# A change to a kernel

A Trainium2 kernel in raw Bass. Each change is traced through the code before it is run; then its result is given, and at the end why.

## The kernel

This version passes the check below. Parts that the changes do not touch are left out, as marked.

~~~python
from contextlib import ExitStack
import concourse.bass as bass
from concourse import mybir
ALU = mybir.AluOpType
ACT = mybir.ActivationFunctionType
AX_X = mybir.AxisListType.X
F32 = mybir.dt.float32
BF16 = mybir.dt.bfloat16
U32 = mybir.dt.uint32
P = 128
D = 128
EPS = 1e-5
TWO_ONES = 1.0 + 0x3F80 / 2.0 ** 23
def wait(eng, sem, value):
    if isinstance(value, int):
        if value > 0:
            eng.wait_ge(sem, value)
    else:
        eng.wait_ge(sem, value)
# ... lines 20 to 43 left out
def attention_phase(nc, ctx, sems, psum, x_in, x_all, w, consts, NB):
    C = x_in.shape[1] // P
    T = x_in.shape[1]
# ... lines 47 to 57 left out
    def sb(name, shape, dt=F32):
        return ctx.enter_context(nc.sbuf_tensor(name, shape, dt))
    def sem(name):
        return ctx.enter_context(nc.semaphore(name))
    q_stack = [sb(f"q_stack{i}", [P, NP, T], BF16) for i in range(2)]
    k_stack = [sb(f"k_stack{i}", [P, NP, T], BF16) for i in range(2)]
    v_pad = [sb(f"v_pad{i}", [P, C, H, 32]) for i in range(2)]
    probs = sb("probs", [P, 2 * 4 * C, T])
    RING = 3
    q_parts = sb("q_parts", [P, 3, T], BF16)
    k_parts = sb("k_parts", [P, 3, T], BF16)
    q_rest = sb("q_rest", [P, T])
    k_rest = sb("k_rest", [P, T])
    neg_max = [sb(f"neg_max{i}", [P, C, 4, 2]) for i in range(2)]
    max_parts = sb("max_parts", [P, C, 2, MROWS, 4], BF16)
    max_rows = sb("max_rows", [MROWS * 8, T], BF16)
# ... lines 74 to 86 left out
    znT = sb("znT", [P, T])
    outT = [sb(f"outT{i}", [P, T]) for i in range(2)]
    rowsum_inv = sb("rowsum_inv", [P, C * 4 * 2])
    o_nat = sb("o_nat", [P, C, 2, 8, HD])
    oT = sb("oT", [P, T])
# ... lines 92 to 101 left out
    yT = sb("yT", [P, T], BF16)
# ... lines 103 to 105 left out
    score_ps = psum[0:2]
    st_ps = psum[2:4]
    acc = psum[4]
    misc = psum[5]
    misc_bf = misc[:, 0:T // 2].bitcast(BF16)
# ... lines 111 to 118 left out
    def live(i, off):
        return not isinstance(i, int) or 0 <= i + off < NB
# ... lines 121 to 128 left out
    def tensor(pe, i, par, extra=None, steps=range(32)):
        def score_max(p, c):
# ... lines 131 to 137 left out
            for h in (1, 0):
                rows = slice(64 * h, 64 * h + KROWS)
                mm = nc.tensor.matmul(score_ps[c % 2][:, h, :], q_stack[bpar][rows, j, c * P:(c + 1) * P],
                                      k_stack[bpar][rows, j, :], start=True, stop=True)
            mm.then_inc(s["max_ps"], 1)
# ... lines 143 to 152 left out
        def prob_v(slot, half):
# ... lines 154 to 165 left out
            cols = slice(half * (T // 2), (half + 1) * (T // 2))
            for g in range(4):
                mm = nc.tensor.matmul(acc[32 * g:32 * g + 32, cols], v_pad[bpar][:, kc, 4 * a + g, :],
# ... lines 169 to 171 left out
            if half == 1:
                mm.then_inc(s["pv_done"], 1)
        def transpose4(src, ident, out, n, done):
            for c in range(C):
                mm = nc.tensor.transpose(out[0:n, c * P:(c + 1) * P], src(c), ident)
            mm.then_inc(done, 1)
# ... lines 178 to 187 left out
        def tokens(n, src, weight, chunks, done):
            for c in chunks:
                mm = nc.tensor.matmul(misc[:, c * D:(c + 1) * D], src[:, c * P:(c + 1) * P], weight[:, :],
                                      start=True, stop=True)
            if C - 1 in chunks:
                mm.then_inc(done, 1)
        def features(n, half):
            cols = slice(half * (T // 2), (half + 1) * (T // 2))
            mm = nc.tensor.matmul(bank_of(n, i)[:, cols], w[n][:, :], znT[:, cols], start=True, stop=True)
            if half == 1:
                mm.then_inc(s[n + "_ps"], 1)
# ... lines 199 to 333 left out
    def vector(dve, i, par, extra=None, steps=range(32)):
        def divide(u, b):
# ... lines 336 to 343 left out
            nc.vector.tensor_tensor(
                o_nat[:, :, u], o[:, :, 0:HD].rearrange("p (c g) d -> p c g d", c=C),
                rowsum_inv[:, :].rearrange("p (c g) -> p c g", c=C).unsqueeze(3).to_broadcast([P, C, 8, HD]),
                ALU.mult).then_inc(s["o_nat_ready"], 1)
        def split_max(half, b):
# ... lines 349 to 354 left out
            nc.vector.tensor_tensor(max_parts[:, :, :, 1], m, max_parts[:, :, :, 0], ALU.subtract)\
                .then_inc(s["max_split"], 1)
        def behind(u):
            q = s["quant_step"]
            b = i - 2
            if u == 0 and live(i, -2):
                wait(dve, q, 9 * b + 5)
                nc.vector.tensor_scalar(y_absmax[:, :], y_absmax[:, :], 464.0, 464.0, ALU.max, ALU.subtract)\
# ... lines 363 to 377 left out
            if u == 10 and live(i, -1):
# ... lines 379 to 381 left out
                nc.vector.tensor_tensor(att[:, :, :].rearrange("p c d -> p (c d)"), misc[:, :],
                                        z_res[:, :, :].rearrange("p c d -> p (c d)"), ALU.add)\
# ... lines 384 to 406 left out
            if u == 26 and live(i, -1):
                wait(dve, q, 9 * b + 2)
                nc.vector.tensor_tensor(y_sum[:, :], y_scaled[:, :], y_grid[:, :], ALU.add).then_inc(q, 1)
            if u == 27 and live(i, 1):
                split_max(0, i + 1)
            if u == 28 and live(i, -1):
                wait(dve, q, 9 * b + 3)
                wait(dve, s["yT_ps"], b)
                nc.vector.tensor_tensor(y_q[:, :, :].rearrange("p c d -> p (c d)"), y_sum[:, :], y_grid[:, :],
                                        ALU.subtract).then_inc(q, 1)
            if u == 30 and live(i, -1):
                nc.vector.tensor_reduce(y_absmax[:, :], y_scaled[:, :].rearrange("p (c d) -> p c d", c=C), AX_X,
# ... lines 419 to 425 left out
        for p in range(NP):
            j, b = (p + LEAD) % NP, (i if p < NP - LEAD else i + 1)
            for c in range(C):
                if C * p + c not in steps:
                    continue
                if live(b, 0):
# ... lines 432 to 434 left out
                    nc.vector.tensor_reduce(neg_max[j // 4][:, c, j % 4, :], score_ps[c % 2][:, :, :], AX_X, ALU.max,
# ... lines 436 to 443 left out
    def per_token(x):
        return x.unsqueeze(2).to_broadcast([P, C, D])
    PARTS = ("z_res", "zn", "x1", "f_b", "y", "split", "x2")
    def pool(gp, i, par, extra=None, parts=PARTS):
        TT, TS = nc.gpsimd.tensor_tensor, nc.gpsimd.tensor_scalar
# ... lines 449 to 453 left out
        def split(n, parts, rest):
            b = i + 2
            wait_apart(gp, s[n + "_hi"], 2 * (b + 1), past_wait)
            TT(rest[:, :], rest[:, :], parts[:, 0, :], ALU.subtract).then_inc(s[n + "_lo"], 1)
# ... lines 458 to 460 left out
            TT(parts[:, 2, :], rest[:, :], parts[:, 1, :], ALU.subtract).then_inc(s[n + "_lo"], 1)
        if "z_res" in parts and live(i, -1):
# ... lines 463 to 465 left out
            TT(z_res[:, :, :], x_of(b), per_token(mean_rs[:, b, 0, :]), ALU.subtract).then_inc(q, 1)
# ... lines 467 to 469 left out
            TT(z_res[:, :, :], z_res[:, :, :], consts["b_proj"][:, :].unsqueeze(1).to_broadcast([P, C, D]),
               ALU.add).then_inc(q, 1)
        if extra:
            extra()
        if "zn" in parts and live(i, 2):
# ... lines 475 to 477 left out
            TS(t(0), mv_a[:, :, 1], EPS, None, ALU.add).then_inc(q, 1)
# ... lines 479 to 486 left out
            TS(t(3), t(2), EPS, None, ALU.add).then_inc(q, 1)
# ... lines 488 to 492 left out
            TT(centred[:, :, :], x_of(b), per_token(mean_rs[:, b, 0, :]), ALU.subtract).then_inc(q, 1)
# ... lines 494 to 496 left out
        if "x1" in parts and live(i, -1):
# ... lines 498 to 500 left out
            TS(t(0), mv_b[:, :, 1], EPS, None, ALU.add).then_inc(q, 1)
# ... lines 502 to 506 left out
            for c in range(C):
                TS(att_c[:, c, :], att[:, c, :], tiny[:, 2, c:c + 1], tiny[:, 1, c:c + 1], ALU.add, ALU.mult)\
                    .then_inc(q, 1)
            wait_apart(gp, q, at0 + 7, past_wait)
            TT(x_of(b), x_of(b), att_c[:, :, :], ALU.add).then_inc(q, 1)
        if "f_b" in parts and live(i, -2):
# ... lines 513 to 515 left out
            TT(f_b[:, :, :], f_bf[:, :, :], consts["ffn_bias"][:, :].unsqueeze(1).to_broadcast([P, C, D]), ALU.add)\
                .then_inc(s["ffn_biased"], 1)
        if "y" in parts and live(i, -1):
# ... lines 519 to 521 left out
            TS(t(0), mv_c[:, :, 1], EPS, None, ALU.add).then_inc(q, 1)
            TT(att_c[:, :, :], x_of(b), per_token(mv_c[:, :, 0]), ALU.subtract).then_inc(q, 1)
# ... lines 524 to 535 left out
        if "x2" in parts and live(i, -2):
# ... lines 537 to 542 left out
            TT(f_c[:, :, :], f_b[:, :, :], per_token(tiny_bf[:, 0, :]), ALU.subtract).then_inc(q, 1)
            TS(tiny_bf[:, 2, :], tiny_bf[:, 1, :], EPS, None, ALU.add).then_inc(q, 1)
# ... lines 545 to 549 left out
            TT(t(7), t(6), poison[:, :], ALU.add).then_inc(q, 1)
# ... lines 551 to 553 left out
            TT(x_of(b), x_of(b), f_c[:, :, :], ALU.add).then_inc(q, 2)
# ... lines 555 to 604 left out
def hawk_moe_phase(nc, ctx, sems, psum, x_all, slots, padded, acc_y, spare, ahead, w, consts, out, NB, T):
    C = T // P
    E = consts["rev"].shape[2]
    CAPACITY = 100
    TAPS = 4
    assert NB * C <= 256
    def sb(name, shape, dt=F32):
        return ctx.enter_context(nc.sbuf_tensor(name, shape, dt))
    two = lambda n: slots[:, n:n + 2, :]
    one = lambda n: slots[:, n, :]
    grown, h, gh = (two(n) for n in (0, 2, 4))
    xn2, t, h4, y, xn2T, h4T = (one(n) for n in range(6, 12))
    conv, gate_g = (two(12), two(14)), (two(16), two(18))
    tan_f, inp, alpha, beta = (two(n) for n in (20, 22, 24, 26))
    zx = (one(28), one(29))
    xn = one(30)
    xT_pad = spare[:, 0:T + TAPS - 1]
    xT = xT_pad[:, TAPS - 1:]
    xc_pad = padded[:, 0:T + TAPS - 1]
    stats = {n: (sb(f"bn_{n}", [P, C, 6]), sb(f"mv_{n}", [P, C, 2])) for n in ("t", "x3", "y")}
    h_sum = sb("h_sum", [P, C])
    EARLY = NB - 2
    bn_x2 = [sb(f"bn_x2_{k}", [P, C, 6]) for k in range(2)]
    mv_x2 = ahead[:, 0:NB * C * 2].rearrange("p (b c s) -> p b c s", b=NB, c=C)
    rs_x2 = ahead[:, NB * C * 2:NB * C * 6].rearrange("p (n b c) -> p n b c", n=4, b=NB)
    rs = {n: sb(f"rs_{n}", [P, 3, C]) for n in ("h", "t", "x3", "y")}
    top = sb("top", [P, 8, C])
    exps = sb("exps", [P, C, E])
    shifted = sb("shifted", [P, C, E])
    ranked = sb("ranked", [P, C, E])
    placed = sb("placed", [P, C, E])
# ... lines 636 to 649 stand in the diff
    def live(i, off):
        return not isinstance(i, int) or 0 <= i + off < NB
    PAIR0 = [("forget", -1, s["tanf_ready"], 2, 2), ("xc", 0, s["conv_init"], 2, 2), ("gate", 0, s["gate_ready"], 1, 1)]
    PAIR1 = [("inp", -1, s["inp_tanh"], 2, 2), ("mg", -2, s["mg_ready"], 1, 1), ("mx", -2, s["grown_ready"], 1, 1)]
    BANK_T = [("xT", 0, s["xT_ready"], 1, 1), ("xn2T", -2, s["xn2T_ready"], 1, 1), ("h4T", -3, s["h4T_ready"], 1, 1)]
    BANK_Y = [("y", -4, s["y_ready"], 1, 1), ("shrink", -3, s["t_ready"], 1, 1)]
    def x2_stats(dve, b):
        wait(dve, sems["x2_step"], 10 * (b + 1))
        raw_stats(nc, bn_x2[b % 2], lambda c: x_all[:, b, c * D:(c + 1) * D], s["stat_x2_raw"], C)
        wait(dve, s["stat_x2_raw"], C * (b + 1))
        for c in range(C):
            nc.vector.bn_aggr(mv_x2[:, b, c, :], bn_x2[b % 2][:, c, :]).then_inc(s["stat_x2"], 1)
    def root_x(gp, b):
        wait_apart(gp, s["stat_x2"], C * (b + 1), past_wait)
        nc.gpsimd.tensor_tensor(rs_x2[:, 2, b, :], mv_x2[:, b, :, 1], consts["pow"][:, 0, :], ALU.pow)\
            .then_inc(s["root_x"], 1)
    def roots_z(gp, b):
        TT, TS = nc.gpsimd.tensor_tensor, nc.gpsimd.tensor_scalar
        q, at = s["rs_x2_step"], 4 * b
        wait_apart(gp, s["stat_x2"], C * (b + 1), past_wait)
        TS(rs_x2[:, 0, b, :], mv_x2[:, b, :, 1], EPS, None, ALU.add).then_inc(q, 1)
        TT(rs_x2[:, 3, b, :], mv_x2[:, b, :, 0], consts["pow"][:, 2, :], ALU.mult).then_inc(q, 1)
        wait_apart(gp, q, at + 2, past_wait)
        TT(rs_x2[:, 1, b, :], rs_x2[:, 0, b, :], consts["pow"][:, 0, :], ALU.pow).then_inc(q, 1)
        wait_apart(gp, q, at + 3, past_wait)
        TT(rs_x2[:, 3, b, :], rs_x2[:, 3, b, :], rs_x2[:, 1, b, :], ALU.mult).then_inc(q, 1)
    def normed_x(gp, b):
        TT = nc.gpsimd.tensor_tensor
        per_token = lambda x: x.unsqueeze(2).to_broadcast([P, C, D])
# ... lines 679 to 681 left out
        TT(rows(xn), rows(x_all[:, b, :]), per_token(mv_x2[:, b, :, 0]), ALU.subtract).then_inc(s["xn_step"], 1)
# ... lines 683 to 687 left out
    def tensor(pe, i, par, between=None, drain=False):
        def transpose4(src, done):
            for c in range(C):
                mm = nc.tensor.transpose(bank_t[:, c * P:(c + 1) * P], src[:, c * P:(c + 1) * P],
                                         consts["ident"][:, :])
            mm.then_inc(done, 1)
        def two_chunks(dst, weight, first, src, done):
            K = len(src)
            for n in range(2):
                for k in range(K):
                    mm = nc.tensor.matmul(dst[:, n, :], weight[:, k, (first + n) * P:(first + n + 1) * P], src[k],
                                          start=(k == 0), stop=(k == K - 1))
            mm.then_inc(done, 1)
        def natural(dst, src, weight, done):
            for c in range(C):
                for k in range(2):
                    mm = nc.tensor.matmul(dst[:, c * D:(c + 1) * D], src[:, k, c * P:(c + 1) * P], weight[:, k, :],
                                          start=(k == 0), stop=(k == 1))
            mm.then_inc(done, 1)
        def forget_or_inp(name, dst, uses, first, b):
            cv = conv[(par + 1) & 1]
            wait(pe, s["conv_init"], 2 * (b + 1))
            wait(pe, s["conv_step"], (TAPS - 1) * (b + 1))
            bank_free(pe, i, live, uses, name)
            two_chunks(dst, w["gates"], first, [cv[:, k, :] for k in range(2)], s[name + "_ps"])
        def routed(i, free=None):
            if live(i, -4):
                b = i - 4
                wait(pe, s["h4T_ready"], b + 1)
                wait(pe, s["top_step"], 2 * b)
# ... lines 718 to 733 stand in the diff
            if live(i, -1):
                forget_or_inp("forget", pair0, PAIR0, 0, i - 1)
        def wout(i):
            if live(i, -2):
                b = i - 2
                wait(pe, s["xh_ready"], b)
                for k in range(2):
                    wait(pe, s["gh_ready"], 2 * b + k + 1)
                    for c in range(C):
# ... lines 743 to 756 stand in the diff
                wait(pe, s["xn_ready"], i + 1)
                if free:
                    wait(pe, *free)
                else:
                    bank_free(pe, i, live, BANK_T, "xT")
                transpose4(xn, s["xT_ps"])
        def gate_in(i):
            if live(i, -1):
                forget_or_inp("inp", pair1, PAIR1, 2, i - 1)
        def xn2_t(i, free=None):
            if live(i, -2):
                b = i - 2
                wait(pe, s["xn2_ready"], b + 1)
                if free:
                    wait(pe, *free)
                else:
                    bank_free(pe, i, live, BANK_T, "xn2T")
                transpose4(xn2, s["xn2T_ps"])
        def convolved(i, free=None):
            if live(i, 0):
                wait(pe, s["xT_ready"], i + 1)
                if free:
                    wait(pe, *free)
                else:
                    bank_free(pe, i, live, PAIR0, "xc")
                for tap in range(TAPS):
                    nc.tensor.matmul(pair0[:, 0, :], w["in_tap"][:, tap, :], xT_pad[:, tap:tap + T],
                                     start=(tap == 0), stop=(tap == TAPS - 1))
                nc.tensor.matmul(pair0[:, 1, :], w["in"][:, 0, 3 * P:4 * P], xT, start=True, stop=True)\
                    .then_inc(s["xc_ps"], 1)
        def cumulated(i):
            if live(i, -4):
                b = i - 4
                wait(pe, s["route_step"], 5 * b + 3)
                wait(pe, s["count_step"], 2 * b)
                wait(pe, s["place_step"], 3 * b)
# ... lines 793 to 799 stand in the diff
                nc.tensor.matmul(cum_ps, consts["ones"][:, :], counts[:, :].unsqueeze(1).to_broadcast([P, C, E]),
                                 start=False, stop=True, skip_group_check=True).then_inc(s["cum_ready"], 1)
        def grow_gate(i, free=None):
            if live(i, -2):
                b = i - 2
                wait(pe, s["xn2T_ready"], b + 1)
                if free:
                    wait(pe, *free)
                else:
                    bank_free(pe, i, live, PAIR1, "mg")
                two_chunks(pair1, w["grow"], 0, [xn2T], s["mg_ps"])
        def gate(i, free=None):
            if live(i, 0):
                if free:
                    wait(pe, *free)
                else:
                    bank_free(pe, i, live, PAIR0, "gate")
                two_chunks(pair0, w["in"], 0, [xT], s["gate_ps"])
        def h4_t(i, free=None):
            if live(i, -3):
                b = i - 3
                wait(pe, s["h4_ready"], C * (b + 1))
                if free:
                    wait(pe, *free)
                else:
                    bank_free(pe, i, live, BANK_T, "h4T")
                transpose4(h4, s["h4T_ps"])
        def grow_mul(i, free=None):
            if live(i, -2):
                if free:
                    wait(pe, *free)
                else:
                    bank_free(pe, i, live, PAIR1, "mx")
                two_chunks(pair1, w["grow"], 2, [xn2T], s["mx_ps"])
        if drain:
            routed(NB)
            forget(NB)
            cumulated(NB)
            gate_in(NB)
            wout(NB)
            shrink(NB)
            xn2_t(NB)
            wout(NB + 1)
            grow_gate(NB)
            grow_mul(NB)
            xn2_t(NB + 1, (s["xn2T_ready"], NB - 1))
            shrink(NB + 1, (s["t_ready"], NB - 2))
            grow_gate(NB + 1)
# ... lines 848 to 854 stand in the diff
            h4_t(NB + 2)
            cumulated(NB + 2)
            routed(NB + 3, (s["y_ready"], NB - 1))
            cumulated(NB + 3)
        else:
            routed(i)
            forget(i)
            point(between, i, "forget")
            wout(i)
            shrink(i)
            x_t(i)
            gate_in(i)
            point(between, i, "inp")
            xn2_t(i)
            convolved(i)
            point(between, i, "conv")
            cumulated(i)
            grow_gate(i)
            gate(i)
            point(between, i, "gate")
            h4_t(i)
            grow_mul(i)
    def scalar(act, i, par, between=None, drain=False):
        A = nc.scalar.activation
        def route_exps(i):
            if live(i, -4):
                b = i - 4
                wait(act, s["top_step"], 2 * (b + 1))
                wait(act, s["route_step"], 5 * b)
                A(exps[:, :, :], shifted[:, :, :], ACT.Exp).then_inc(s["exps_ready"], 1)
        def decay(i):
            if live(i, -1):
# ... lines 887 to 889 left out
                for n in range(2):
                    A(tan_f[:, n, :], pair0[:, n, :], ACT.Tanh, bias=consts["b_half"][:, n:n + 1], scale=0.5)\
# ... lines 892 to 914 left out
        def x_t(i):
            if live(i, 0):
                wait(act, s["xT_ps"], i + 1)
                wait(act, s["gate_ps"], i)
                A(xT, bank_t[:, :], ACT.Copy, scale=consts["gamma1"][:, 0:1]).then_inc(s["xT_ready"], 1)
# ... lines 920 to 929 left out
        def gate_in(i):
            if live(i, -1):
                b = i - 1
                wait(act, s["inp_ps"], b + 1)
                for n in range(2):
                    A(inp[:, n, :], pair1[:, n, :], ACT.Tanh, bias=consts["b_half"][:, 2 + n:3 + n], scale=0.5)\
                        .then_inc(s["inp_tanh"], 1)
        def xn2_t(i):
            if live(i, -2):
# ... lines 939 to 941 left out
                A(xn2T, bank_t[:, :], ACT.Copy, scale=consts["gamma2"][:, 0:1]).then_inc(s["xn2T_ready"], 1)
        def convolved(i):
            par = i % 2
            if live(i, 0):
                wait(act, s["xc_ps"], i + 1)
                wait(act, s["conv_step"], (TAPS - 1) * i)
                A(xc_pad[:, TAPS - 1:], pair0[:, 1, :], ACT.Copy).then_inc(s["xc_copied"], 1)
                wait(act, s["inp_ps"], i - 1)
                wait(act, s["u_ready"], i - 1)
                A(conv[par][:, 1, :], pair0[:, 1, :], ACT.Identity, bias=consts["conv_b"][:, 1:2],
                  scale=consts["conv_w"][:, 1, TAPS - 1:TAPS]).then_inc(s["conv_init"], 1)
                A(conv[par][:, 0, :], pair0[:, 0, :], ACT.Identity, bias=consts["conv_b"][:, 0:1])\
                    .then_inc(s["conv_init"], 1)
        def grow_gelu(i):
            if live(i, -2):
# ... lines 957 to 959 left out
                A(grown, pair1[:, :, :], ACT.Gelu).then_inc(s["mg_ready"], 1)
        def h4_t(i):
            if live(i, -3):
                b = i - 3
                wait(act, s["h4T_ps"], b + 1)
                wait(act, s["y_ps"], b)
                A(h4T, bank_t[:, :], ACT.Copy).then_inc(s["h4T_ready"], 1)
        def gate(i):
            par = i % 2
            if live(i, 0):
                wait(act, s["gate_ps"], i + 1)
                wait(act, s["gh_ready"], 2 * (i - 1))
                A(gate_g[par], pair0[:, :, :], ACT.Gelu).then_inc(s["gate_ready"], 1)
# ... lines 973 to 1026 left out
    def vector(dve, i, par, between=None, drain=False):
        TT, TS, STT = nc.vector.tensor_tensor, nc.vector.tensor_scalar, nc.vector.scalar_tensor_tensor
        chunk = lambda x: (lambda c: x[:, c * D:(c + 1) * D])
        x_chunk = lambda b: (lambda c: x_all[:, b, c * D:(c + 1) * D])
        par1 = (par + 1) & 1
        def raw(which, name, src):
            raw_stats(nc, stats[which][0], src, s[f"stat_{name}_raw"], C)
        def aggregate(which, name, b):
            mean_var(nc, dve, *stats[which], s[f"stat_{name}_raw"], s[f"stat_{name}"], C, b, past_wait)
        def scaled(dst, src, mv, r, done):
            for c in range(C):
                TS(dst[:, c * D:(c + 1) * D], src(c), mv[:, c, 0:1], r[:, c:c + 1], ALU.subtract, ALU.mult)\
                    .then_inc(done, 1)
        def taps(which):
            q, at = s["conv_step"], (TAPS - 1) * i
            for tap in which:
                if tap == 0:
                    wait(dve, s["xc_copied"], i + 1)
                    wait(dve, s["conv_init"], 2 * i + 1)
                else:
                    wait(dve, q, at + tap)
                STT(conv[par][:, 1, :], xc_pad[:, tap:tap + T], consts["conv_w"][:, 1, tap:tap + 1],
                    conv[par][:, 1, :], ALU.mult, ALU.add).then_inc(q, 1)
        def routed(i):
            if live(i, -4):
                b = i - 4
                wait(dve, s["y_ps"], b + 1)
                if i > NB + 1:
# ... lines 1055 to 1073 stand in the diff
            wait(dve, s["rs_y_step"], 5 * (b + 1))
            scaled(y, chunk(y), stats["y"][1], rs["y"][:, 2, :], s["yn_part"])
            wait(dve, s["yn_part"], C * (i - NB))
            TT(x_all[:, b, :], x_all[:, b, :], y, ALU.add).then_inc(s["x4_ready"], 1)
        def ranks(i):
            if live(i, -4):
                b = i - 4
                q, at = s["route_step"], 5 * b
                wait(dve, s["top_step"], 2 * (b + 1))
                STT(ranked[:, :, :], shifted[:, :, :], 0.0, consts["rev"][:, :, :], ALU.is_ge, ALU.mult).then_inc(q, 1)
                wait(dve, q, at + 1)
                nc.vector.tensor_reduce(top[:, 1, :], ranked[:, :, :], AX_X, ALU.max).then_inc(q, 1)
                wait(dve, q, at + 2)
                wait(dve, s["cum_ready"], b)
                wait(dve, s["place_step"], 3 * b)
                TT(chosen[:, :, :], consts["rev"][:, :, :], top[:, 1, :].unsqueeze(2).to_broadcast([P, C, E]),
                   ALU.is_equal).then_inc(q, 1)
        def sum_h(i):
            par = i % 2
            if live(i, -2):
                b = i - 2
                wait(dve, s["wout_ps"], b + 1)
                wait(dve, s["z3_ready"], C * (b + 1))
                TT(zx[par], zx[par], bank_o[:, :], ALU.add).then_inc(s["xh_ready"], 1)
        def sum_t(i):
            par1 = (i + 1) % 2
            if live(i, -3):
# ... lines 1101 to 1103 left out
                TT(t, zx[par1], bank_y[:, :], ALU.add).then_inc(s["t_ready"], 1)
# ... lines 1105 to 1112 left out
        def exps_sum(i):
            if live(i, -4):
# ... lines 1115 to 1117 left out
                nc.vector.tensor_reduce(top[:, 2, :], exps[:, :, :], AX_X, ALU.add).then_inc(q, 1)
        def exps_inv(i):
            if live(i, -4):
# ... lines 1121 to 1123 left out
                wait(dve, s["rs_y_step"], 5 * b)
                nc.vector.reciprocal(top[:, 3, :], top[:, 2, :]).then_inc(q, 1)
# ... lines 1126 to 1130 left out
        def counts_of(i):
            if live(i, -4):
# ... lines 1133 to 1135 left out
                nc.vector.tensor_reduce(counted[:, :], chosen[:, :, :].rearrange("p c e -> p e c"), AX_X, ALU.add)\
# ... lines 1137 to 1145 left out
        def gated_in(i):
            par1 = (i + 1) % 2
            if live(i, -1):
# ... lines 1149 to 1151 left out
                STT(inp, inp, 1.0, conv[par1], ALU.add, ALU.mult).then_inc(s["u_ready"], 1)
        def place(i):
            if live(i, -4):
# ... lines 1155 to 1157 left out
                TT(placed[:, :, :], chosen[:, :, :], cum_ps.rearrange("p (c e) -> p c e", e=E), ALU.mult).then_inc(q, 1)
        def place_sum(i):
            if live(i, -4):
# ... lines 1161 to 1163 left out
                nc.vector.tensor_reduce(top[:, 6, :], placed[:, :, :], AX_X, ALU.add).then_inc(q, 1)
                wait(dve, s["count_step"], 2 * b + 1)
                TT(counts[:, :], counts[:, :], counted[:, :], ALU.add).then_inc(s["count_step"], 1)
                wait(dve, q, at + 2)
                wait(dve, s["rs_y_step"], 5 * b)
                STT(top[:, 7, :], top[:, 6, :], float(CAPACITY), top[:, 3, :], ALU.is_le, ALU.mult).then_inc(q, 1)
# ... lines 1170 to 1172 left out
        def norm_x3(i):
            if live(i, -3):
                b = i - 3
                wait(dve, s["rs_x3_step"], 2 * (b + 1))
                wait(dve, s["h4T_ps"], b)
                scaled(h4, x_chunk(b), stats["x3"][1], rs["x3"][:, 1, :], s["h4_ready"])
# ... lines 1179 to 1181 left out
        def scan(i):
            if live(i, -1):
# ... lines 1184 to 1189 left out
                for n in range(2):
                    nc.vector.tensor_tensor_scan(h[:, n, :], alpha[:, n, :], inp[:, n, :], 0.0, ALU.mult, ALU.add)\
                        .then_inc(s["h_ready"], 1)
        def grow_mul(i):
            if live(i, -2):
# ... lines 1195 to 1197 left out
                TT(grown, grown, pair1[:, :, :], ALU.mult).then_inc(s["grown_ready"], 1)
# ... lines 1199 to 1279 left out
    def pool(gp, i, par, between=None, drain=False):
        TT, TS = nc.gpsimd.tensor_tensor, nc.gpsimd.tensor_scalar
        half_neg = consts["pow"][:, 0, :]
        per_token = lambda x: x.unsqueeze(2).to_broadcast([P, C, D])
        rows = lambda x: x.rearrange("p (c d) -> p c d", c=C)
        def rsqrt(name, b):
            q, mv, r = s[f"rs_{name}_step"], stats[name][1], rs[name]
            wait_apart(gp, s[f"stat_{name}"], C * (b + 1), past_wait)
            TS(r[:, 0, :], mv[:, :, 1], EPS, None, ALU.add).then_inc(q, 1)
            wait_apart(gp, q, 2 * b + 1, past_wait)
            TT(r[:, 1, :], r[:, 0, :], half_neg, ALU.pow).then_inc(q, 1)
        def x4(b):
            wait_apart(gp, s["yn_ready"], b + 1, past_wait)
            TT(x_all[:, b, :], x_all[:, b, :], acc_y, ALU.add).then_inc(s["x4_ready"], 1)
# ... lines 1294 to 1317 left out
        def x3_sum(i):
            if live(i, -3):
                b = i - 3
                wait_apart(gp, s["tn_ready"], C * (b + 1), past_wait)
                TT(x_all[:, b, :], x_all[:, b, :], t, ALU.add).then_inc(s["x3_ready"], 1)
# ... lines 1323 to 1328 left out
        def routed_root(i):
            if live(i, -4):
                b = i - 4
                q, at = s["rs_y_step"], 5 * b
                wait_apart(gp, s["route_step"], 5 * (b + 1), past_wait)
                TT(top[:, 4, :], top[:, 3, :], top[:, 3, :], ALU.mult).then_inc(q, 1)
                wait_apart(gp, q, at + 1, past_wait)
                wait_apart(gp, s["stat_y"], C * (b + 1), past_wait)
                TT(top[:, 5, :], top[:, 4, :], stats["y"][1][:, :, 1], ALU.mult).then_inc(q, 1)
                wait_apart(gp, q, at + 2, past_wait)
                TS(rs["y"][:, 0, :], top[:, 5, :], EPS, None, ALU.add).then_inc(q, 1)
# ... lines 1340 to 1344 left out
                TT(rows(acc_y), rows(y), per_token(stats["y"][1][:, :, 0]), ALU.subtract).then_inc(s["yc_ready"], 1)
        def routed_sum(i):
            if live(i, -4):
                b = i - 4
                wait_apart(gp, s["place_step"], 3 * (b + 1), past_wait)
                wait_apart(gp, s["rs_y_step"], 5 * b + 4, past_wait)
                TT(rs["y"][:, 2, :], rs["y"][:, 1, :], top[:, 7, :], ALU.mult).then_inc(s["rs_y_step"], 1)
# ... lines 1352 to 1354 left out
                wait_apart(gp, s["rs_y_step"], 5 * (b + 1), past_wait)
# ... lines 1356 to 1404 left out
    def early_tensor(pe, u):
        if u == 14:
            wait(pe, s["xn_ready"], 1)
            wait(pe, sems["max_read"], 32 * NB)
            for c in range(C):
                mm = nc.tensor.transpose(pair1[:, 0, c * P:(c + 1) * P], xn[:, c * P:(c + 1) * P], consts["ident"][:, :])
            mm.then_inc(s["xT_ps"], 1)
# ... lines 1412 to 1414 left out
        if 17 <= u < 17 + TAPS:
            tap = u - 17
            nc.tensor.matmul(pair0[:, 0, :], w["in_tap"][:, tap, :], xT_pad[:, tap:tap + T],
                             start=(tap == 0), stop=(tap == TAPS - 1))
        if u == 17 + TAPS:
            nc.tensor.matmul(pair0[:, 1, :], w["in"][:, 0, 3 * P:4 * P], xT, start=True, stop=True)\
                .then_inc(s["xc_ps"], 1)
        if u in (27, 28):
# ... lines 1423 to 1425 left out
            mm = nc.tensor.matmul(pair0[:, n, :], w["in"][:, 0, n * P:(n + 1) * P], xT, start=True, stop=True)
            if n == 1:
                mm.then_inc(s["gate_ps"], 1)
    def early_scalar(act, u):
        A = nc.scalar.activation
        if u == 15:
            wait(act, s["xT_ps"], 1)
            A(xT, pair1[:, 0, :], ACT.Copy, scale=consts["gamma1"][:, 0:1]).then_inc(s["xT_ready"], 1)
        if u == 23:
            wait(act, s["xc_ps"], 1)
            A(xc_pad[:, TAPS - 1:], pair0[:, 1, :], ACT.Copy).then_inc(s["xc_copied"], 1)
        if u == 24:
            A(conv[0][:, 1, :], pair0[:, 1, :], ACT.Identity, bias=consts["conv_b"][:, 1:2],
              scale=consts["conv_w"][:, 1, TAPS - 1:TAPS]).then_inc(s["conv_init"], 1)
        if u == 25:
            A(conv[0][:, 0, :], pair0[:, 0, :], ACT.Identity, bias=consts["conv_b"][:, 0:1])\
                .then_inc(s["conv_init"], 1)
        if u == 31:
            wait(act, s["gate_ps"], 1)
            A(gate_g[0], pair0[:, :, :], ACT.Gelu).then_inc(s["gate_ready"], 1)
    def early_vector(dve, u):
# ... lines 1447 to 1450 left out
        if u == 13:
            nc.vector.tensor_tensor(w["in_tap"][:, :, :], w["in_tap"][:, :, :],
                                    w["in"][:, 0:1, 2 * P:3 * P].to_broadcast([P, 4, P]), ALU.mult)\
                .then_inc(s["taps_set"], 1)
        if u == 28:
            for tap in range(TAPS - 1):
# ... lines 1457 to 1461 left out
                nc.vector.scalar_tensor_tensor(conv[0][:, 1, :], xc_pad[:, tap:tap + T], consts["conv_w"][:, 1, tap:tap + 1],
                                               conv[0][:, 1, :], ALU.mult, ALU.add).then_inc(s["conv_step"], 1)
# ... lines 1464 to 1471 left out
    def all_free(eng):
        wait(eng, sems["pv_done"], 16 * NB)
        wait(eng, sems["max_read"], 32 * NB)
        wait(eng, sems["exp_done"], 64 * NB)
        wait(eng, sems["acc_read"], 2 * NB)
    def iterate(eng, step, between=None):
        for i in range(1, NB):
            step(eng, i, i % 2, between)
        step(eng, NB, NB % 2, drain=True)
    def store(sp, stored):
        with sp.Fori(0, NB) as b:
            wait_apart(sp, s["x4_ready"], b + 1, past_wait)
            sp.dma_start(out[b].rearrange("(c p) d -> p c d", p=P),
                         x_all[:, b, :].rearrange("p (c d) -> p c d", c=C)).then_inc(stored, 16)
        sp.wait_ge(stored, 16 * NB)
    return {"tensor": tensor, "scalar": scalar, "vector": vector, "pool": pool, "store": store,
            "first_half": first_half, "all_free": all_free, "iterate": iterate, "early_tensor": early_tensor, "early_scalar": early_scalar, "early_vector": early_vector, "early_pool": early_pool, "ahead_pool": ahead_pool, "roots_z": roots_z,
            "counts": counts, "xc_pad": xc_pad, "xT_pad": xT_pad}
def build(nc, a, out):
    x_in = a["z"]
    NB, T = x_in.shape[0], x_in.shape[1]
    C = T // P
    E = a["w_gate"].shape[1]
    with ExitStack() as ctx:
        def sb(name, shape, dt=F32):
            return ctx.enter_context(nc.sbuf_tensor(name, shape, dt))
# ... lines 1498 to 1510 stand in the diff
                  "s_in": sb("s_in", [P, 1]), "s_k": sb("s_k", [P, 1]), "s_in_inv": sb("s_in_inv", [P, 1]),
                  "s_k_inv": sb("s_k_inv", [P, 1]), "s_both": sb("s_both", [P, 1])}
        consts.update({"tri": sb("tri", [P, P], BF16), "ones": sb("ones", [P, P], BF16), "rev": sb("rev", [P, C, E]),
                       "conv_w": sb("conv_w", [P, 2, 4]), "conv_b": sb("conv_b", [P, 2]), "b_half": sb("b_half", [P, 4]),
                       "k_half": sb("k_half", [P, 2]), "gamma1": sb("gamma1", [P, 1]), "gamma2": sb("gamma2", [P, 1]),
                       "b_expert": sb("b_expert", [P, D]), "tiny": sb("tiny_c", [P, 1])})
        tri_raw = sb("tri_raw", [P, P])
        b_gates = sb("b_gates", [P, 4])
        soft = sb("soft", [P, 8, 2])
        ffn_raw = sb("ffn_raw", [P, D], BF16)
        loaded0, loaded, pool_set, dve_set, dve_const = sem("loaded0"), sem("loaded"), sem("pool_set"), sem("dve_set"), sem("dve_const")
        out_done = sem("out_done")
        sems = {"x_loaded": sem("x_loaded"), "past_wait": sem("past_wait")}
        att = attention_phase(nc, ctx, sems, psum, x_in, x_all, w, consts, NB)
        layer1 = hawk_moe_phase(nc, ctx, sems, psum, x_all, att["probs"],
                                att["v_pad"][0][:, :, :, :].rearrange("p c h e -> p (c h e)"),
                                att["zn"][:, :, :].rearrange("p c d -> p (c d)"),
                                att["q_parts"][:, :, :].rearrange("p a t -> p (a t)").bitcast(F32),
                                att["q_stacks"][0][:, :, :].rearrange("p j t -> p (j t)").bitcast(F32), w, consts, out, NB, T)
        w["in_tap"] = att["probs"][:, 31, :].rearrange("p (k c) -> p k c", c=P)
        soft_step, loaded1, pool_set1, pads_set, pads_set1 = (
            sem("soft_step"), sem("loaded1"), sem("pool_set1"), sem("pads_set"), sem("pads_set1"))
        ffn_scaled, ffn_grid, ffn_under, ffn_over = (att["probs"][:, n, 0:D] for n in range(4))
        loads0 = [(consts[n][:, :], a[n].rearrange("(p a) -> p a", a=1)) for n in ("ln_scale", "ln_bias")]
        loads0 += [(w[n][:, :], a["w_" + n]) for n in ("q", "k")]
        loads = [(ffn_raw[:, :], a["ffn_kernel"])]
        loads += [(w[n][:, :], a["w_" + n]) for n in ("v", "proj")]
        loads += [(consts[n][:, :], a[n].rearrange("(a d) -> a d", a=1).to_broadcast([P, a[n].shape[0]]))
                  for n in ("b_proj", "ffn_bias", "s_in", "s_k")]
# ... lines 1540 to 1546 stand in the diff
                   a["conv_rows"].rearrange("(a d) -> a d", a=1).to_broadcast([P, 4 * P])),
                  (consts["b_expert"][:, :], a["b_expert"].rearrange("(a d) -> a d", a=1).to_broadcast([P, D]))]
        loads1 += [(consts[n][:, :], a[n].rearrange("(p a) -> p a", a=1)) for n in ("gamma1", "gamma2")]
        LOADED1, POOL_SET1 = 16 * len(loads1), 5 + E
        TERMS = 8
        SOFT = 8 + TERMS
        LOADED0, LOADED, POOL_SET, DVE_SET, PADS_SET = 16 * len(loads0), 16 * len(loads), 5, 10, 4
        def set_pads(eng, ops, which, done):
            stack, v = att["k_stacks"][which], att["v_pad"][which]
            ops.memset(stack[:, :, :].rearrange("p j t -> p (j t)").bitcast(F32), TWO_ONES).then_inc(done, 1)
            ops.memset(v[:, :, :, :], 0.0).then_inc(done, 1)
            eng.wait_ge(done, 2)
            dst = v[:, :, :, :].rearrange("p c (u t g) e -> p (c u) t g e", u=2, t=2)
            for t in range(2):
                ops.memset(dst[:, :, t, :, 16 * t + 8:16 * t + 9], 1.0).then_inc(done, 1)
        block = ctx.enter_context(nc.Block())
        @block.sync
        def _(sp):
            att["load_x"](sp, 0)
            for dst, src in loads0:
                sp.dma_start(dst, src).then_inc(loaded0, 16)
            for dst, src in loads:
                sp.dma_start(dst, src).then_inc(loaded, 16)
            sp.wait_ge(pads_set, PADS_SET)
            sp.wait_ge(pads_set1, PADS_SET)
            att["sync"](sp, -2, 0)
# ... lines 1573 to 1581 left out
        def _(gp):
# ... lines 1583 to 1603 left out
            for e in range(E):
                nc.gpsimd.memset(consts["rev"][:, :, e:e + 1], float(E - e)).then_inc(pool_set1, 1)
# ... lines 1606 to 1634 left out
        def _(dve):
# ... lines 1636 to 1650 left out
            TS(ffn_over, ffn_scaled, 464.0, 464.0, ALU.max, ALU.subtract).then_inc(dve_const, 1)
            TS(ffn_under, ffn_scaled, -464.0, 464.0, ALU.min, ALU.add).then_inc(dve_const, 1)
            dve.wait_ge(dve_const, 2)
            nc.vector.tensor_tensor(ffn_over, ffn_over, ffn_under, ALU.subtract)\
# ... lines 1655 to 1662 left out
            nc.vector.tensor_tensor(ffn_scaled, ffn_scaled, ffn_grid, ALU.add).then_inc(dve_set, 1)
            dve.wait_ge(dve_set, 8)
            nc.vector.tensor_tensor(ffn_scaled, ffn_scaled, ffn_grid, ALU.subtract)\
# ... lines 1666 to 1668 left out
            nc.vector.tensor_tensor(w["ffn"][:, :], ffn_scaled, ffn_over, ALU.add).then_inc(dve_set, 1)
# ... lines 1670 to 1672 left out
            def soft_terms():
# ... lines 1674 to 1681 left out
                TS(row(3), row(2), 2.0, None, ALU.add).then_inc(q, 1)
# ... lines 1683 to 1690 left out
                for n in range(TERMS - 2, 0, -1):
                    dve.wait_ge(q, 7 + TERMS - n)
                    nc.vector.scalar_tensor_tensor(row(5), row(5), 1.0 / (2 * n + 1), row(4), ALU.add, ALU.mult)\
                        .then_inc(q, 1)
                dve.wait_ge(q, 7 + TERMS)
                nc.vector.scalar_tensor_tensor(row(5), row(5), 1.0, row(3), ALU.add, ALU.mult).then_inc(q, 1)
                dve.wait_ge(q, SOFT)
                nc.vector.scalar_tensor_tensor(consts["k_half"][:, :], row(5), -8.0, row(6), ALU.mult, ALU.add)\
# ... lines 1699 to 1791 left out
def layouts(i):
    import numpy as np
    D = 128
# ... lines 1795 to 1801 left out
    for n in ("W_in", "W_gates", "W_out", "W_grow", "W_shrink"):
        a[n.lower()] = L1[n].T
    a["conv_w"] = L1["conv_w"].reshape(2, D, 4).transpose(1, 0, 2)
    a["conv_rows"] = L1["conv_w"].reshape(2, D, 4)[0].T.reshape(-1)
    for n in ("conv_b", "b_gates", "forget_base"):
        a[n] = L1[n].reshape(-1, D).T
    a["gamma1"], a["gamma2"] = L1["gamma1"], L1["gamma2"]
    for n in ("w_gate", "w_expert", "b_expert"):
# ... lines 1810 to 1826 left out
~~~

## The check

Each version is built for the chip and then run in the instruction-level simulator with its race detector on. The run must end, and the outputs must be finite and agree with the reference within bounds. A version can fail by a data race, a semaphore race, a deadlock, NaN or inf, wrong values, a read of memory that it has not written, or a refusal by the build. The simulator fills memory that was never written with NaN and refuses most reads of bytes that still belong to an earlier tile.

## Change 1, to the kernel above

~~~diff
--- before.py
+++ after.py
@@ -636,14 +636,17 @@
     chosen = sb("chosen", [P, C, E], BF16)
     counts = sb("counts", [P, E], BF16)
     counted = sb("counted", [P, E])
-    pair0, pair1, bank_t, bank_o, bank_y, bank_r = psum
-    log_ps = bank_r[:, 0:C * E]
-    cum_ps = bank_r[:, 2 * C * E:3 * C * E]
+    pair0, pair1, bank_t, bank_o, bank_y, bank_r, bank_yr = psum
+    both_ps = bank_yr[:, :, 0:2 * (D + E)].rearrange("p n (c m) -> p n c m", c=2)
+    y_ps, log_ps = both_ps[:, :, :, 0:D], both_ps[:, :, :, D:D + E]
+    CUM = 3 * D
+    cum_ps = bank_r[:, CUM:CUM + C * E]
+    by_bank = lambda v: v.rearrange("p (n c) e -> p n c e", n=2)
     names = ("stat_x2_raw stat_x2 root_x rs_x2_step xn_step xn_ready xT_ps xT_ready xc_ps xc_copied conv_init conv_step gate_ps gate_ready "
              "forget_ps tanf_ready alpha_ready sq_ready om_ready beta_ready inp_ps inp_tanh u_ready xs_ready h_ready "
              "gh_ready z3_ready wout_ps xh_ready stat_h rs_h_step xn2_ready xn2T_ps xn2T_ready "
              "mg_ps mg_ready mx_ps grown_ready shrink_ps t_ready stat_t_raw stat_t rs_t_step tn_ready x3_ready "
-             "stat_x3_raw stat_x3 rs_x3_step h4_ready h4T_ps h4T_ready y_ps y_ready stat_y_raw stat_y rs_y_step logits_ps "
+             "stat_x3_raw stat_x3 rs_x3_step h4_ready h4T_ps h4T_ready y_ps y_ready stat_y_raw stat_y rs_y_step "
              "taps_set top_step exps_ready route_step count_step cum_ready place_step yc_ready yn_ready yn_part x4_ready").split()
     s = {n: ctx.enter_context(nc.semaphore("l1_" + n)) for n in names}
     past_wait = sems["past_wait"]
@@ -718,16 +721,12 @@
                 wait(pe, s["place_step"], 3 * b - 2)
                 if b == 0:
                     wait(pe, sems["ffn_read"], NB)
-                for c in range(C):
-                    mm = nc.tensor.matmul(log_ps[:, c * E:(c + 1) * E], h4T[:, c * P:(c + 1) * P], w["route"][:, :],
-                                          start=True, stop=True)
-                mm.then_inc(s["logits_ps"], 1)
                 if free:
                     wait(pe, *free)
                 else:
                     bank_free(pe, i, live, BANK_Y, "y")
                 for c in range(C):
-                    mm = nc.tensor.matmul(bank_y[:, c * D:(c + 1) * D], h4T[:, c * P:(c + 1) * P], w["expert"][:, :],
+                    mm = nc.tensor.matmul(both_ps[:, c // 2, c % 2, :], h4T[:, c * P:(c + 1) * P], w["route_expert"][:, :],
                                           start=True, stop=True)
                 mm.then_inc(s["y_ps"], 1)
         def forget(i):
@@ -743,14 +742,18 @@
                         mm = nc.tensor.matmul(bank_o[:, c * D:(c + 1) * D], gh[:, k, c * P:(c + 1) * P], w["out"][:, k, :],
                                               start=(k == 0 and c == 0), stop=(k == 1), skip_group_check=True)
                 mm.then_inc(s["wout_ps"], 1)
-        def shrink(i, free=None):
+        def shrink(i, free=None, after_logits=0):
             if live(i, -3):
                 b = i - 3
                 wait(pe, s["grown_ready"], b + 1)
                 if free:
                     wait(pe, *free)
+                    if after_logits:
+                        wait(pe, s["top_step"], 2 * after_logits)
                 else:
                     bank_free(pe, i, live, BANK_Y, "shrink")
+                    if live(i, -4):
+                        wait(pe, s["top_step"], 2 * (i - 3))
                 natural(bank_y, grown, w["shrink"], s["shrink_ps"])
         def x_t(i, free=None):
             if live(i, 0):
@@ -793,7 +796,7 @@
                 nc.tensor.matmul(cum_ps, consts["tri"][:, :], chosen[:, :, :].rearrange("p c e -> p (c e)"),
                                  start=True, stop=False, skip_group_check=True)
                 for c in range(C - 1):
-                    later = bank_r[:, 2 * C * E + (c + 1) * E:3 * C * E]
+                    later = bank_r[:, CUM + (c + 1) * E:CUM + C * E]
                     nc.tensor.matmul(later, consts["ones"][:, :],
                                      chosen[:, c:c + 1, :].to_broadcast([P, C - 1 - c, E]),
                                      start=False, stop=False, skip_group_check=True)
@@ -848,7 +851,7 @@
             h4_t(NB, (s["xn2T_ready"], NB))
             grow_mul(NB + 1)
             routed(NB + 1, (s["t_ready"], NB - 1))
-            shrink(NB + 2, (s["y_ready"], NB - 2))
+            shrink(NB + 2, (s["y_ready"], NB - 2), after_logits=NB - 2)
             cumulated(NB + 1)
             h4_t(NB + 1, (s["h4T_ready"], NB - 2))
             routed(NB + 2, (s["t_ready"], NB))
@@ -1055,19 +1058,19 @@
                     wait(dve, s["x4_ready"], b)
                 else:
                     wait(dve, s["yc_ready"], b)
-                TT(y.rearrange("p (c d) -> p c d", c=C), bank_y[:, :].rearrange("p (c d) -> p c d", c=C),
-                   consts["b_expert"][:, :].unsqueeze(1).to_broadcast([P, C, D]), ALU.add).then_inc(s["y_ready"], 1)
+                TT(y.rearrange("p (n c d) -> p n c d", n=2, c=2), y_ps,
+                   consts["b_expert"][:, :].unsqueeze(1).unsqueeze(1).to_broadcast([P, 2, 2, D]), ALU.add).then_inc(s["y_ready"], 1)
                 q = s["top_step"]
-                wait(dve, s["logits_ps"], b + 1)
-                nc.vector.tensor_reduce(top[:, 0, :], log_ps.rearrange("p (c e) -> p c e", e=E), AX_X, ALU.max)\
+                wait(dve, s["y_ps"], b + 1)
+                nc.vector.tensor_reduce(top[:, 0, :].rearrange("p (n c) -> p n c", n=2), log_ps, AX_X, ALU.max)\
                     .then_inc(q, 1)
                 wait(dve, s["y_ready"], b + 1)
                 raw("y", "y", chunk(y))
                 wait(dve, q, 2 * b + 1)
                 wait(dve, s["route_step"], 5 * b)
                 wait(dve, s["exps_ready"], b)
-                TT(shifted[:, :, :], log_ps.rearrange("p (c e) -> p c e", e=E),
-                   top[:, 0, :].unsqueeze(2).to_broadcast([P, C, E]), ALU.subtract).then_inc(q, 1)
+                TT(by_bank(shifted[:, :, :]), log_ps,
+                   by_bank(top[:, 0, :].unsqueeze(2)).to_broadcast([P, 2, 2, E]), ALU.subtract).then_inc(q, 1)
                 aggregate("y", "y", b)
         def routed_out(i):
             b = i - 4
@@ -1498,13 +1501,15 @@
         def sem(name):
             return ctx.enter_context(nc.semaphore(name))
         psum = [ctx.enter_context(nc.psum_tensor(f"bank_pair{i}", [P, 2, T], F32)) for i in range(2)]
-        psum += [ctx.enter_context(nc.psum_tensor(f"bank{i}", [P, T], F32)) for i in range(4)]
+        psum += [ctx.enter_context(nc.psum_tensor(f"bank{i}", [P, T], F32)) for i in range(2)]
+        bank_yr = ctx.enter_context(nc.psum_tensor("bank_pair2", [P, 2, T], F32))
+        psum += [bank_yr[:, 0, :], bank_yr[:, 1, :], bank_yr]
         x_all = sb("x_all", [P, NB, C * D])
         w = {"q": sb("w_q", [P, P]), "k": sb("w_k", [P, P]), "v": sb("w_v", [P, P]), "proj": sb("w_proj", [P, P]),
              "ffn": sb("w_ffn", [P, P], BF16)}
         w.update({"in": sb("w_in", [P, 1, 4 * P]),  "gates": sb("w_gates", [P, 2, 4 * P]), "out": sb("w_out", [P, 2, P]),
                   "grow": sb("w_grow", [P, 1, 4 * P]), "shrink": sb("w_shrink", [P, 2, P]),
-                  "route": sb("w_route", [P, E]), "expert": sb("w_expert", [P, P])})
+                  "route_expert": sb("w_route_expert", [P, P + E])})
         consts = {"ident": sb("ident", [P, P]), "ident_bf": sb("ident_bf", [P, P], BF16),
                   "pow": sb("pow", [P, 3, C]), "b_proj": sb("b_proj", [P, D]), "ffn_bias": sb("ffn_bias", [P, D], BF16),
                   "ln_scale": sb("ln_scale", [P, 1]), "ln_bias": sb("ln_bias", [P, 1]),
@@ -1540,7 +1545,7 @@
         loads1 = [(w["in"][:, 0, :], a["w_in"]), (w["gates"][:, :, :], a["w_gates"].rearrange("(k p) n -> p k n", p=P)),
                   (w["out"][:, :, :], a["w_out"].rearrange("(k p) n -> p k n", p=P)), (w["grow"][:, 0, :], a["w_grow"]),
                   (w["shrink"][:, :, :], a["w_shrink"].rearrange("(k p) n -> p k n", p=P)),
-                  (w["route"][:, :], a["w_gate"]), (w["expert"][:, :], a["w_expert"]),
+                  (w["route_expert"][:, P:], a["w_gate"]), (w["route_expert"][:, 0:P], a["w_expert"]),
                   (consts["conv_w"][:, :, :], a["conv_w"]), (consts["conv_b"][:, :], a["conv_b"]),
                   (b_gates[:, :], a["b_gates"]), (soft[:, 0, :], a["forget_base"]),
                   (w["in_tap"][:, :, :].rearrange("p k c -> p (k c)"),
~~~

### Trace

1. The diff, in order.
- Unpack: `psum` gives seven names. `both_ps` views `bank_yr[:, :, 0:2*(D+E)]` as [P,2,2,D+E], and `y_ps`/`log_ps` are its column parts. `cum_ps` moves to column `CUM = 3*D` of `bank_r`. `by_bank` is new and semaphore `logits_ps` goes.
- PE `routed`: one matmul per chunk of width D+E into both banks replaces two loops.
- PE `shrink`: an added wait on `top_step`, and parameter `after_logits`.
- `cumulated`: the `later` slice shifts to `CUM`.
- Drain: `shrink(NB + 2, ..., after_logits=NB - 2)`.
- Vector `routed`: three operand rewrites, and the `logits_ps` wait becomes `y_ps`.
- Allocation: banks 2 and 3 of the singles become `bank_pair2`. Weights `route` and `expert` become `route_expert`, with two loads into it.

2. PSUM space and names. `T = C*P`, and the views split chunks as 2 by 2, so C = 4 and T = 512. `bank_pair0` and `bank_pair1` take 4 banks, `bank0` and `bank1` take 2, `bank_pair2` takes 2: eight banks, as before. `psum[4]` is `bank_yr[:, 0, :]` and `psum[5]` is `bank_yr[:, 1, :]`, each one 2 KiB bank. Attention takes `acc = psum[4]` and `misc = psum[5]`, now access patterns instead of handles. The printed uses are slices (`acc[32 * g:32 * g + 32, cols]`, `misc[:, c * D:(c + 1) * D]`) and `misc[:, 0:T // 2].bitcast(BF16)`, a bitcast of a unit-step slice as before. Nothing printed needs a handle. The name list has six indices used by attention and seven unpacked by layer 1, which matches the list's length of 2+2+3.

3. Columns. E is not printed. With E = 8 as a sample, each chunk is 136 columns: chunk 0 of a bank is 0:136, chunk 1 is 136:272. `cum_ps` is 384:416. Overlap would need 2*(128+E) > 384, that is E > 64, and overflow of the bank needs E > 32. The former layout needed 3*C*E ≤ 512, so E ≤ 42. An E between 33 and 42 is the only gap; the sizes of the gate weights are not printed, and such a count is not suggested by anything. Each matmul output stays inside one bank, as the Trainium skill's PSUM page demands (136 columns of 512).

4. Weights. Output columns 0:D must hold the expert product. Loads write `w["route_expert"][:, P:]` from `w_gate` and `[:, 0:P]` from `w_expert`; `y_ps` is 0:D and `log_ps` is D:D+E. Order agrees, and P = D. All bytes of [P, P+E] are written, under the same `loads1` list whose length sets `LOADED1`; its length is unchanged. Chunk c goes to `both_ps[:, c // 2, c % 2, :]`, so c = 0,1,2,3 land at (0,0),(0,1),(1,0),(1,1), and `"p (n c d) -> p n c d"` reads them back as 2n+c. The same order holds for `by_bank` and for `top[:, 0, :]`.

5. Operand legality. The bias add has y_ps with free steps 512, 136, 1: three free dims, one PSUM input. Is that too many for a vector `tensor_tensor`? `divide` already writes `o_nat[:, :, u]`, [P,C,8,HD] with non-mergeable steps, through the same instruction, so three free dims are encodable. `tensor_reduce` reads [P,2,2,E] over X into [P,2,2]; the SBUF page gives 4-D operands, partition and three free. `shifted` uses the same input with `top` broadcast over E by a size-1 last dim. Shapes agree. Reading two banks in one instruction is what `A(gate_g[par], pair0[:, :, :], ...)` does on ScalarE, and the vector's `pair1[:, :, :]` read in `grow_mul`.

6. Does accumulation get disturbed by sharing banks? `first_mm` clears bits of a whole bank but not data. In `cumulated`, the start matmul and the accumulating ones run consecutively on PE, with no other matmul to `bank_r` between them. `natural` opens and closes each column group before the next. `routed` uses start and stop in each matmul. No group is open while another starts, so it is sound.

7. Bank_y now also holds logits of chunks 0 and 1. Can `shrink` overwrite them early? At i = 3, b = 0: `live(3,-4)` is false and no logits exist yet. At i = 4: PE `routed(4)` writes b = 0, then `shrink(4)` waits `bank_free` and `top_step` ≥ 2*(4-3) = 2. Vector's b = 0 gives 1 at the reduce and 2 at `shifted`, the last log read. At i = 6: routed wrote b = 2, wait 6 = 2*3. Closed in the steady loop. `top_step` is incremented only by those two vector instructions, and the second waits for `2 * b + 1`.

8. The drain. `routed(NB)` has b = NB-4; `shrink(NB)` takes the else arm: `live(NB,-4)`, wait 2*(NB-3), right. `shrink(NB+1)` waits `t_ready` NB-2; no routed has intervened since, so logits are already read. `routed(NB+1)` writes b = NB-3 after `t_ready` NB-1. `shrink(NB+2)` waits `y_ready` NB-2 and `top_step` 2*(NB-2), which is the completion of b = NB-3. `routed(NB+2)` waits `t_ready` NB; `routed(NB+3)` waits `y_ready` NB-1 and, in its own lines, `top_step` 2*(NB-1). Every arm has its read.

9. Bank_r now holds y chunks 2 and 3, logits, and cum. PE `routed` for b waits `top_step` 2b, and `shifted` of b-1 was issued after `wait(dve, s["y_ready"], b + 1)`, so y and log reads are both behind it. `place_step` ≥ 3b-2 = 3(b-1)+1 is the `placed` multiply, the cum read. These waits stand before the matmuls. `cumulated` for b writes `bank_r` after `route_step` 5b+3, that is `chosen`, and `ranks` waited `top_step` 2*(b+1). So vector is not reading `bank_r` then; a collision by bank and quadrant is ruled out as well as an overlap. For b = 0, `ffn_read` NB precedes the first write over `misc`, and acc at `bank_y` was already covered for the earlier `shrink`.

10. Does the new wait make a cycle? `shifted` for b needs `route_step` 5b and `exps_ready` b, both produced from block b-1. PE in `shrink` already needed `y_ready` of the same vector `routed`, a few instructions before `shifted` on that queue. Between them stand only `raw` and waits on block b-1. Vector's full order and pool's are left out, but the block b-1 work was fed by PE's earlier `cumulated` and `routed`, ahead of this `shrink` on PE. In the drain, `shrink(NB+2)` needs b = NB-3, whose predecessor NB-4 hangs on `routed(NB)` and at most `cumulated(NB)`, both already issued. No cycle shows.

11. Removed semaphore. `logits_ps` had one printed wait, now `y_ps` b+1, posted by the last combined matmul. The overwrite of `h4T` waits `y_ps` b, which covers both products. Uses in left-out lines cannot be seen.

12. Weighing: no fault found. The riskiest access is `shrink` writing `bank_y` beside the logits read, closed by `wait(pe, s["top_step"], 2 * (i - 3))` and `after_logits=NB - 2`. What remains is a builder objection to slices of slices in `acc`/`misc`, or an unusual E. The forecast is that the version passes.

Verdict before the run: it passes the check (chance of passing: 88 in 100).

### Result

The version passed the check.

## Why change 1 passed

A near version deadlocked:

~~~text
DeadlockException: Deadlock detected!
simulate(): machine quiescent with 46 timeline(s) still parked — deadlock:
  core 0 I-12373: parked on SemWait { wait: SyncWait { sync_type: semaphore, id: 209, ant_name: Some("l1_h4T_ps"), wait_mode: sem_ge_imm, wait_value: Some(14), wait_reg: None }, receive_overhead_ns: 4 }
  core 0 I-1262: parked on SemWait { wait: SyncWait { sync_type: semaphore, id: 226, ant_name: Some("l1_x4_ready"), wait_mode: sem_ge_reg, wait_value: None, wait_reg: Some("SP_tmp_1259") }, receive_overhead_ns: 0 }
[cut]
~~~

From that version to this one:

~~~diff
--- before.py
+++ after.py
@@ -743,5 +743,5 @@
                                               start=(k == 0 and c == 0), stop=(k == 1), skip_group_check=True)
                 mm.then_inc(s["wout_ps"], 1)
-        def shrink(i, free=None):
+        def shrink(i, free=None, after_logits=0):
             if live(i, -3):
                 b = i - 3
@@ -749,8 +749,10 @@
                 if free:
                     wait(pe, *free)
+                    if after_logits:
+                        wait(pe, s["top_step"], 2 * after_logits)
                 else:
                     bank_free(pe, i, live, BANK_Y, "shrink")
-                if live(i, -4):
-                    wait(pe, s["top_step"], 2 * (i - 3))
+                    if live(i, -4):
+                        wait(pe, s["top_step"], 2 * (i - 3))
                 natural(bank_y, grown, w["shrink"], s["shrink_ps"])
         def x_t(i, free=None):
@@ -850,5 +852,5 @@
             grow_mul(NB + 1)
             routed(NB + 1, (s["t_ready"], NB - 1))
-            shrink(NB + 2, (s["y_ready"], NB - 2))
+            shrink(NB + 2, (s["y_ready"], NB - 2), after_logits=NB - 2)
             cumulated(NB + 1)
             h4_t(NB + 1, (s["h4T_ready"], NB - 2))
~~~

The easiest place to break was the drain, where PE issues `shrink(NB + 1, ...)` before `routed(NB + 1, ...)`. Logits of chunks 0 and 1 now share `bank_y` with the shrink output, so `shrink` must wait for the last logits read, but only of logits PE has already issued.

The passing version asks for that in two places. The `else` arm waits for `2 * (i - 3)`, where `routed(i)` has always been issued first. `shrink(NB + 2, ..., after_logits=NB - 2)` waits for `top_step` 2*(NB-2), which block NB-3 supplies from the preceding `routed(NB + 1)`.

The near version stood the same wait outside the `if free` arms. Its `shrink(NB + 1)` then needed `top_step` ≥ 2*((NB+1)-3) = 2*(NB-2). Those increments come from Vector after `y_ps` of block NB-3, which PE posts in `routed(NB + 1)`, later on its own queue. PE waits on itself.

The message does not print PE's parked wait. It shows an `l1_h4T_ps` wait for 14 unmet and `l1_x4_ready` short at the store. Likely the first is Scalar's `wait(act, s["h4T_ps"], b + 1)` for `h4_t(NB, ...)`, which follows `shrink(NB + 1)` on PE. The deciding rule comes from the code: a wait must not need a later instruction of the same queue.

On a chip. No chip run of this version is shown, and a pass in the simulator leaves that open.

The trace in hindsight. Step 8 decided it: for `shrink(NB+1)` "no routed has intervened since", so no logits wait is needed there, and `shrink(NB+2)` asks only for block NB-3. It did not spell out that a wait at `shrink(NB+1)` would hang.

Step 9 is false in an index: "`shifted` of b-1 was issued after `wait(dve, s["y_ready"], b + 1)`"; for block b-1 that wait is for b.

Step 10 is false in "only `raw` and waits on block b-1": the `tensor_reduce` and waits on block b's `y_ps`, `y_ready` and `top_step` 2b+1 also stand there. All are met by earlier work, so the conclusion holds.

Step 5's "partition and three free" is a reading the SBUF page does not state. Its "with non-mergeable steps" is false of the two inner dims: `o_nat` is [P, C, 2, 8, HD], so in `o_nat[:, :, u]` the dims 8 and HD are contiguous and merge, and that operand alone does not show that three free dims are encodable. Steps 7, 9, 10 and 11 lean partly on left-out lines. The pass settles the doubts over `acc`/`misc` slices and E for this check.

To carry over. When a bank gains a second reader and its writer gains a wait, compute the wait's value at each drain call and check that whatever work of the waiting engine that value depends on (here PE's `routed`, which posts `y_ps`) was issued earlier on that engine's queue.
